# A change to a kernel

A Trainium2 kernel in raw Bass. Each change is traced through the code before it is run; then its result is given, and at the end why.

## The inputs

From the reference program:

~~~python
kernel_name = 'mk_flamingo_gated_d1_seqx_r4_81bc9b'
~~~

The reference program's inputs, by name, type and shape:

~~~text
x: float32 [4, 1024, 256]
ctx_1024: float32 [4, 154, 256]
g_xattn: float32 [1]
g_ffn: float32 [1]
L0_xattn_Wq: float32 [256, 256]
L0_xattn_bq: float32 [256]
L0_xattn_Wk: float32 [256, 256]
L0_xattn_bk: float32 [256]
L0_xattn_Wv: float32 [256, 256]
L0_xattn_bv: float32 [256]
L0_xattn_Wo: float32 [256, 256]
L0_xattn_bo: float32 [256]
L0_ffn_W1: float32 [256, 1024]
L0_ffn_b1: float32 [1024]
L0_ffn_W2: float32 [1024, 256]
L0_ffn_b2: float32 [256]
~~~

## The kernel

This version passes the check below. Parts that the changes do not touch are left out, as marked.

~~~python
import concourse.bass as bass
from concourse import mybir
from contextlib import ExitStack
B, T, S, D, F = 4, 1024, 154, 256, 1024
P = 128
TILES = 4
GROUP = TILES * P
GROUPS = B * T // GROUP
PER_BATCH = T // GROUP
KD = D // P
KF = F // P
HID_RING = 4
SR = S - P
TOPK = 32
ROUNDS = TOPK // 8
STEPS = 4 * ROUNDS + 1
SCALE = float(D) ** -0.5
EPS = 1e-5
WARM_UPS = 8
TAKEN = -3.4e38
PIECES = [(0, S), (S, B * S)]
def gated_block(nc, x, x_t, w_k, w_q, ctx_t, w_vo, small, w1, w2, out):
    f32, f32r = mybir.dt.float32, mybir.dt.float32r
    ALU, ACT = mybir.AluOpType, mybir.ActivationFunctionType
    stack = ExitStack()
    with stack:
        def sb(name, shape, dt=f32):
            return stack.enter_context(nc.sbuf_tensor(name, shape, dt))
        def bank(name):
            return stack.enter_context(nc.psum_tensor(name, [P, 512], f32))
        def sem(name):
            return stack.enter_context(nc.semaphore(name))
        with ExitStack() as early:
            def sb_early(name, shape, dt=f32):
                return early.enter_context(nc.sbuf_tensor(name, shape, dt))
            wk_in = sb_early("wk_in", [P, KD, D + 1])
            wq_in = sb_early("wq_in", [P, KD, D + 1])
# ... lines 38 to 45 left out
            w1_in = sb_early("w1_in", [P, KD, F])
        x2b = sb("x2b", [P, TILES, D])
        hid = sb("hid", [P, HID_RING, GROUP])
        hid_hi = sb("hid_hi", [P, KF, GROUP], f32r)
        hid_lo = sb("hid_lo", [P, KF, GROUP], f32r)
        w2_in = sb("w2_in", [P, KF, D])
        x_all = sb("x_all", [P, GROUPS, TILES * D])
        small_in = sb("small_in", [P, 2 + KF + 2 * D])
        wk_t, bk = wk_in[:, :, 0:D], wk_in[:, :, D:D + 1]
# ... lines 55 to 105 left out
        z_ps = [bank("z_ps0"), bank("z_ps1")]
        tr_ps = [bank("tr_ps0"), bank("tr_ps1")]
        sc_ps = [bank("sc_ps0"), bank("sc_ps1")]
        y_ps = [bank("y_ps0"), bank("y_ps1")]
        last_z_ps = z_ps + sc_ps
        k_ps = [z_ps, [y_ps[1], tr_ps[1]]]
        key_ps = [tr_ps, z_ps]
        k_loaded, q_loaded, vo_loaded, small_loaded = sem("k_loaded"), sem("q_loaded"), sem("vo_loaded"), sem("small_loaded")
        ctx_loaded = [sem("ctx_first_loaded"), sem("ctx_others_loaded")]
# ... lines 115 to 126 left out
        vals_ps_made, vals_copied = sem("vals_ps_made"), sem("vals_copied")
        first_biased, others_biased = sem("first_biased"), sem("others_biased")
        vals_hi_made, vals_lo_made = sem("vals_hi_made"), sem("vals_lo_made")
        rest_moved = sem("rest_moved")
        w1_hi_made, w2_hi_made, b2_made = sem("w1_hi_made"), sem("w2_hi_made"), sem("b2_made")
        w1_lo_made, w2_lo_made = sem("w1_lo_made"), sem("w2_lo_made")
        stats1_step, norm1_step = sem("stats1_step"), sem("norm1_step")
        xt_hi_made, xt_lo_made = sem("xt_hi_made"), sem("xt_lo_made")
        first_xt_hi_made, first_xt_lo_made = sem("first_xt_hi_made"), sem("first_xt_lo_made")
        scores_made, scaled_part, scaled_made = sem("scores_made"), sem("scaled_part"), sem("scaled_made")
        topk_step, probs_made = sem("topk_step"), sem("probs_made")
        picked_made, rest_copied, inv_made = sem("picked_made"), sem("rest_copied"), sem("inv_made")
        pt_ps_made, pt_hi_made, pt_lo_made, att_made = sem("pt_ps_made"), sem("pt_hi_made"), sem("pt_lo_made"), sem("att_made")
        x2_made, stats2_step, norm2_step, x2n_made = sem("x2_made"), sem("stats2_step"), sem("norm2_step"), sem("x2n_made")
        x2nt_ps_made, x2nt_hi_made, x2nt_lo_made = sem("x2nt_ps_made"), sem("x2nt_hi_made"), sem("x2nt_lo_made")
        z_made, hid_made, hid_hi_made = sem("z_made"), sem("hid_made"), sem("hid_hi_made")
        hid_lo_made, last_lo_made = sem("hid_lo_made"), sem("last_lo_made")
        x2b_made, ffn_made, y_made, y_stored = sem("x2b_made"), sem("ffn_made"), sem("y_made"), sem("y_stored")
        vector_waited, pool_waited = sem("vector_waited"), sem("pool_waited")
        def above_zero(count):
            return not isinstance(count, int) or count > 0
        def apart(eng, waited, index):
            if not isinstance(index, int):
                eng.sem_inc(waited, 1)
        def sweep(eng, turn):
            turn(None, None, 0)
            turn(0, None, 1)
            turn(1, 0, 2)
            with eng.Fori(2, GROUPS - 1) as i:
                turn(i, i - 1, i + 1)
            turn(GROUPS - 1, GROUPS - 2, None)
            turn(None, GROUPS - 1, None)
        block = stack.enter_context(nc.Block())
        @block.sync
        def _(sp):
            def load_xt(i):
                if isinstance(i, int) and i == 1:
                    sp.wait_ge(first_xt_lo_made, 2)
                else:
                    sp.wait_ge(xt_lo_made, i - 1)
                sp.dma_start(xt_in[:], x_t[bass.ds(i, 1)].rearrange("a p k n -> p (a k) n")).then_inc(xt_loaded, 16)
            def load_x(i):
                sp.wait_ge(x_loaded, 16 * i)
                sp.dma_start(x_all[:, bass.ds(i, 1), :], x[bass.ds(i, 1)].rearrange("a p n -> p a n")).then_inc(x_loaded, 16)
            def store(i):
                for p in range(2):
                    cols = slice(2 * p * D, 2 * (p + 1) * D)
                    sp.wait_ge(y_made, 2 * i + p + 1)
                    sp.dma_start(out[bass.ds(i, 1), :, cols].rearrange("a p n -> p a n"),
                                 y[:, 2 * p:2 * p + 2, :].rearrange("p j d -> p (j d)").unsqueeze(1)).then_inc(y_stored, 16)
            sp.dma_start(wk_in[:], w_k).then_inc(k_loaded, 16)
            sp.dma_start(wq_in[:], w_q).then_inc(q_loaded, 16)
            sp.dma_start(x_all[:, 0, :], x[0]).then_inc(x_loaded, 16)
            sp.dma_start(xt_in[:], x_t[0]).then_inc(xt_loaded, 16)
            sp.dma_start(wvo_in[:], w_vo).then_inc(vo_loaded, 16)
            sp.dma_start(small_in[:], small).then_inc(small_loaded, 16)
            sp.dma_start(ctx_in[:, :, S:B * S], ctx_t[:, :, S:B * S]).then_inc(ctx_loaded[1], 16)
            sp.dma_start(w1_in[:], w1).then_inc(w1_loaded, 16)
            load_xt(1)
            sp.dma_start(w2_in[:], w2).then_inc(w2_loaded, 16)
            load_x(1)
            load_x(2)
            load_xt(2)
            sp.wait_ge(others_biased, 1)
            for b in range(1, B):
                for r in range(3):
                    sp.dma_start(stacked[32 * r:32 * (r + 1), b - 1, :], values[32 * (b - 1):32 * b, B + 1, :]).then_inc(rest_moved, 16)
            load_x(3)
            load_xt(3)
            store(0)
            with sp.Fori(4, GROUPS) as i:
                load_x(i)
                load_xt(i)
                store(i - 3)
            with sp.Fori(GROUPS - 3, GROUPS) as i:
                store(i)
            sp.wait_ge(y_stored, 2 * 16 * GROUPS)
        @block.tensor
        def _(pe):
            mm = pe.matmul
            def warm_up():
                pe.wait_ge(vector_zeroed, 1)
                for _ in range(WARM_UPS):
                    mm(y_ps[0][:, 0:P], ones[:], ones[:], start=True, stop=True)
            def project_keys(h, m):
                lo, hi = PIECES[h]
                if h == 0 and m == 0:
                    pe.wait_ge(k_loaded, 16)
                if m == 0:
                    pe.wait_ge(ctx_loaded[h], 16)
                for k in range(KD):
                    last = mm(k_ps[h][m][:, 0:hi - lo], wk_t[:, k, m * P:(m + 1) * P], ctx_in[:, k, lo:hi],
                              start=k == 0, stop=k == KD - 1)
                last.then_inc(k_proj_ps_made, 1)
            def fold_keys(h, m):
                lo, hi = PIECES[h]
                if h == 1:
                    pe.wait_ge(vals_copied, 2)
                if h == 0:
                    pe.wait_ge(wq_step, 3 * KD)
                for k in range(KD):
                    pe.wait_ge(k_proj_made, KD * h + k + 1)
                    last = mm(key_ps[h][m][:, 0:hi - lo], wq[:, k, m * P:(m + 1) * P], k_proj[:, k, lo:hi],
                              start=k == 0, stop=k == KD - 1)
                last.then_inc(keys_ps_made, 1)
            def bias_scores(h):
                lo, hi = PIECES[h]
                if h == 0:
                    pe.wait_ge(wide_made, 1)
                else:
                    pe.wait_ge(sbias_made, 1)
                for k in range(KD):
                    last = mm(y_ps[1][:, 0:hi - lo], bq_wide[:, k, :], k_proj[:, k, lo:hi], start=k == 0, stop=k == KD - 1)
                last.then_inc(sbias_ps_made, 1)
            def fold_values(m):
                pe.wait_ge(vo_loaded, 16)
                for k in range(KD):
                    last = mm(z_ps[m][:, 0:D], wv[:, k, m * P:(m + 1) * P], wo_t[:, k, :], start=k == 0, stop=k == KD - 1)
                last.then_inc(wvo_ps_made, 1)
            def fold_value_bias():
                pe.wait_ge(wide_made, 2)
                for k in range(KD):
                    last = mm(y_ps[0][:, 0:D], bv_wide[:, k, :], wo_t[:, k, :], start=k == 0, stop=k == KD - 1)
                last.then_inc(wvo_ps_made, 1)
            def values_of(n):
# ... lines 252 to 283 left out
            def transpose_picked(a, p):
                if isinstance(a, int) and a == 0 and p == 0:
                    pe.wait_ge(consts_made, 1)
                pe.wait_ge(rest_copied, 2 * a + p + 1)
                if above_zero(2 * (a - 1) + p + 1):
                    pe.wait_ge(x2nt_lo_made, 2 * (a - 1) + p + 1)
                for c in range(2):
                    for t in range(2):
                        last = pe.transpose(tr_ps[p][:, (2 * c + t) * P:(2 * c + t + 1) * P],
                                            picked[:, 2 * p + t, c * P:(c + 1) * P], ident[:])
                last.then_inc(pt_ps_made, 1)
            def attend(a, p):
                pe.wait_ge(pt_lo_made, 4 * a + 2 * p + 2)
                if p == 0:
                    pe.wait_ge(vals_lo_made, 2 if isinstance(a, int) and a < PER_BATCH else 4)
                    if above_zero(2 * (a - 1)):
                        pe.wait_ge(y_made, 2 * (a - 1))
                else:
                    pe.wait_ge(x2_made, TILES * a + 2)
                b = a // PER_BATCH
                for t in range(2):
                    dst = y_ps[0][:, t * D:(t + 1) * D]
                    rows = slice(t * P, (t + 1) * P)
                    hi, lo, rest = (v[:, bass.ds(b, 1), :].rearrange("p o d -> p (o d)") for v in (vals_hi, vals_lo, vals_rest))
                    mm(dst, pt_hi[:, 0, rows], hi, start=True, stop=False)
                    mm(dst, pt_hi[:, 0, rows], lo, start=False, stop=False)
                    mm(dst, pt_lo[:, rows], hi, start=False, stop=False)
                    last = mm(dst, pt_hi[0:96, 1, rows], rest[0:96], start=False, stop=True)
                last.then_inc(att_made, 1)
            def transpose_x2n(a, p):
                pe.wait_ge(x2n_made, TILES * a + 2 * p + 2)
                pe.wait_ge(pt_lo_made, 4 * a + 2 * p + 2)
                for k in range(KD):
                    for t in range(2):
                        last = pe.transpose(tr_ps[p][:, (2 * k + t) * P:(2 * k + t + 1) * P],
                                            x2n[:, 2 * p + t, k * P:(k + 1) * P], ident[:])
                last.then_inc(x2nt_ps_made, 1)
            def ffn_in(g, c, banks):
                if c == 0:
                    pe.wait_ge(x2nt_lo_made, 2 * g + 2)
                if above_zero(KF * g + c - len(banks) + 1):
                    pe.wait_ge(hid_made, KF * g + c - len(banks) + 1)
                dst = banks[c % len(banks)]
                cols = slice(c * P, (c + 1) * P)
                for k in range(KD):
                    mm(dst[:], w1_hi[:, k, cols], x2nt_hi[:, k, :], start=k == 0, stop=False)
                    mm(dst[:], w1_hi[:, k, cols], x2nt_lo[:, k, :], start=False, stop=False)
                    last = mm(dst[:], w1_lo[:, k, cols], x2nt_hi[:, k, :], start=False, stop=k == KD - 1)
                last.then_inc(z_made, 1)
            def ffn_out(a, g, j):
                dst = y_ps[1 - j // 2][:, (j % 2) * D:(j % 2 + 1) * D]
                rows = slice(j * P, (j + 1) * P)
                if j == 0:
                    if isinstance(g, int) and g == 0:
                        pe.wait_ge(w2_lo_made, 1)
                    if above_zero(2 * g - 1):
                        pe.wait_ge(y_made, 2 * g - 1)
                    pe.wait_ge(hid_hi_made, KF * g + KF - 1)
                if j == 2:
                    pe.wait_ge(x2_made, TILES * (g + 1 if a is None else a + 1))
                    if above_zero(2 * g):
                        pe.wait_ge(y_made, 2 * g)
                for c in range(KF):
                    if j == 0 and c == KF - 1:
                        pe.wait_ge(hid_hi_made, KF * g + KF)
                    mm(dst, hid_hi[:, c, rows], w2_hi[:, c, :], start=c == 0, stop=False)
                    mm(dst, hid_hi[:, c, rows], w2_lo[:, c, :], start=False, stop=False)
                for c in range(KF):
                    if j == 0 and c == 0:
                        pe.wait_ge(hid_lo_made, (KF - 1) * (g + 1))
                    if j == 0 and c == KF - 1:
                        pe.wait_ge(last_lo_made, g + 1)
                    last = mm(dst, hid_lo[:, c, rows], w2_hi[:, c, :], start=False, stop=c == KF - 1)
                if j % 2:
                    last.then_inc(ffn_made, 1)
            def first_turn():
                fold_values(0)
                fold_values(1)
                fold_value_bias()
                values_of(0)
                values_of(1)
                scores(0, 1)
                project_keys(1, 0)
                transpose_picked(0, 0)
                project_keys(1, 1)
                fold_keys(1, 0)
                attend(0, 0)
                fold_keys(1, 1)
                transpose_picked(0, 1)
                bias_scores(1)
                attend(0, 1)
                scores(1, 0)
                transpose_x2n(0, 0)
                values_of(2)
                values_of(3)
                values_of(4)
                transpose_x2n(0, 1)
                values_of(5)
                scores(1, 1)
                pe.wait_ge(w1_lo_made, KD)
                pe.wait_ge(sbias_made, 2)
                pe.wait_ge(other_keys_lo_made, 1)
                pe.wait_ge(vals_copied, B + 2)
            def turn(a, g, n):
                if a is None and g is None:
                    scores(n, 0)
                    return
                if g is None:
                    first_turn()
                    return
                banks = last_z_ps if a is None else z_ps
                ffn_in(g, 0, banks)
                if a is not None and above_zero(g):
                    scores(a, 1)
                ffn_in(g, 1, banks)
                ffn_in(g, 2, banks)
                if a is not None:
                    transpose_picked(a, 0)
                ffn_in(g, 3, banks)
                ffn_in(g, 4, banks)
                if a is not None:
                    attend(a, 0)
                ffn_in(g, 5, banks)
                ffn_in(g, 6, banks)
                if a is not None:
                    transpose_picked(a, 1)
                ffn_in(g, 7, banks)
                ffn_out(a, g, 0)
                if a is not None:
                    attend(a, 1)
                ffn_out(a, g, 1)
                if n is not None:
                    scores(n, 0)
                if a is not None:
                    transpose_x2n(a, 0)
                ffn_out(a, g, 2)
                if a is not None:
                    transpose_x2n(a, 1)
                ffn_out(a, g, 3)
# ... lines 423 to 431 left out
        def _(act):
            func = act.activation
            act.dma_start(ctx_in[:, :, 0:S], ctx_t[:, :, 0:S]).then_inc(ctx_loaded[0], 16)
            def copy_k(h, m):
                lo, hi = PIECES[h]
                act.wait_ge(k_proj_ps_made, KD * h + m + 1)
                func(k_proj[:, m, lo:hi], k_ps[h][m][:, 0:hi - lo], ACT.Identity, bias=bk[:, m, :]).then_inc(k_proj_made, 1)
            def first_keys_to_hi():
                for m in range(KD):
                    act.wait_ge(keys_ps_made, m + 1)
                    func(keys[:, m, 0:S], tr_ps[m][:, 0:S], ACT.Copy).then_inc(keys_hi_made, 1)
            def other_keys_to_hi(m):
                act.wait_ge(keys_ps_made, KD + m + 1)
                func(keys_f32[:, m, :], z_ps[m][:, 0:(B - 1) * S], ACT.Copy).then_inc(keys_copied, 1)
                func(keys_by_batch[:, m, 1:B, 0, :], z_ps[m][:, 0:(B - 1) * S].rearrange("p (b s) -> p b s", s=S),
                     ACT.Copy).then_inc(keys_hi_made, 1)
            def copy_score_bias(h):
                lo, hi = PIECES[h]
                act.wait_ge(sbias_ps_made, h + 1)
                func(score_bias[:, lo:hi], y_ps[1][:, 0:hi - lo], ACT.Copy).then_inc(sbias_made, 1)
            def take_tanh():
                act.wait_ge(small_loaded, 16)
                func(tanh_g[:], small_in[:, 0:2], ACT.Tanh).then_inc(tanh_made, 1)
            def fold_wvo():
                act.wait_ge(tanh_made, 1)
                for m in range(KD):
                    act.wait_ge(wvo_ps_made, m + 1)
                    func(wvo[:, m, :], z_ps[m][:, 0:D], ACT.Identity, scale=tanh_g[:, 0:1]).then_inc(wvo_made, 1)
            def scale_bv():
                act.wait_ge(wvo_ps_made, 3)
                func(vo_part[:, 0, :], y_ps[0][:, 0:D], ACT.Identity, scale=tanh_g[:, 0:1]).then_inc(bv_scaled, 1)
            def copy_values(n):
                act.wait_ge(vals_ps_made, n + 1)
                func(values[:, n, :], z_ps[n % 2][:, 0:D], ACT.Copy).then_inc(vals_copied, 1)
            def first_values_to_hi():
                act.wait_ge(first_biased, 1)
                func(vals_hi[:, 0, :], values[:, 0, :], ACT.Copy).then_inc(vals_hi_made, 1)
                func(vals_rest[:, 0, :], values[:, 1, :], ACT.Copy).then_inc(vals_hi_made, 1)
            def other_values_to_hi():
                act.wait_ge(others_biased, 1)
                func(vals_hi[:, 1:B, :], values[:, 2:B + 1, :], ACT.Copy).then_inc(vals_hi_made, 1)
                act.wait_ge(rest_moved, 16 * 3 * (B - 1))
                func(vals_rest[0:96, 1:B, :], stacked[:], ACT.Copy).then_inc(vals_hi_made, 1)
            def w1_to_hi(k):
                act.wait_ge(w1_loaded, 16)
                func(w1_hi[:, k, :], w1_in[:, k, :], ACT.Copy).then_inc(w1_hi_made, 1)
            def w2_to_hi():
                act.wait_ge(w2_loaded, 16)
                func(w2_hi[:], w2_in[:], ACT.Identity, scale=tanh_g[:, 1:2]).then_inc(w2_hi_made, 1)
            def first_xt_to_hi(p):
                act.wait_ge(xt_loaded, 16)
                rows = slice(2 * p * P, 2 * (p + 1) * P)
                func(xt_hi[:, :, rows], xt_in[:, :, rows], ACT.Copy).then_inc(first_xt_hi_made, 1)
            def xt_to_hi(n):
                act.wait_ge(xt_loaded, 16 * (n + 1))
                act.wait_ge(scores_made, 2 * n)
                func(xt_hi[:], xt_in[:], ACT.Copy).then_inc(xt_hi_made, 1)
            def exps(a, p):
                for t in range(2):
                    j = 2 * p + t
                    act.wait_ge(topk_step, (2 * a + p) * STEPS + 3)
                    func(probs[:, j, :], score[:, j, :], ACT.Exp, bias=neg_max[:, j:j + 1], scale=SCALE).then_inc(probs_made, 1)
            def pt_to_hi(a, p):
                act.wait_ge(pt_ps_made, 2 * a + p + 1)
                if above_zero(2 * a + p):
                    act.wait_ge(att_made, 2 * a + p)
                func(pt_hi[:], tr_ps[p][:].rearrange("p (k c) -> p k c", k=2), ACT.Copy).then_inc(pt_hi_made, 1)
            def x2nt_to_hi(a, p):
                act.wait_ge(x2nt_ps_made, 2 * a + p + 1)
                func(x2nt_hi[:, :, 2 * p * P:2 * (p + 1) * P], tr_ps[p][:].rearrange("p (k c) -> p k c", k=KD),
                     ACT.Copy).then_inc(x2nt_hi_made, 1)
            def relu(g, c, banks):
                act.wait_ge(z_made, KF * g + c + 1)
                if c >= HID_RING:
                    act.wait_ge(hid_lo_made, (KF - 1) * g + c - HID_RING + 1)
                elif c < HID_RING - 1 and above_zero(g):
                    act.wait_ge(hid_lo_made, (KF - 1) * (g - 1) + c + KF - HID_RING + 1)
                elif above_zero(g):
                    act.wait_ge(last_lo_made, g)
                func(hid_hi[:, c, :], banks[c % len(banks)][:], ACT.Relu, bias=b1[:, c:c + 1]).then_inc(hid_hi_made, 1)
                func(hid[:, c % HID_RING, :], banks[c % len(banks)][:], ACT.Relu, bias=b1[:, c:c + 1]).then_inc(hid_made, 1)
            def first_turn():
                copy_score_bias(0)
                take_tanh()
                fold_wvo()
                scale_bv()
                exps(0, 0)
                w1_to_hi(0)
                copy_values(0)
                copy_values(1)
                w1_to_hi(1)
                copy_k(1, 0)
                pt_to_hi(0, 0)
                first_values_to_hi()
                copy_k(1, 1)
                exps(0, 1)
                xt_to_hi(1)
                other_keys_to_hi(0)
                pt_to_hi(0, 1)
                other_keys_to_hi(1)
                copy_score_bias(1)
                w2_to_hi()
                x2nt_to_hi(0, 0)
                copy_values(2)
                copy_values(3)
                copy_values(4)
                x2nt_to_hi(0, 1)
                copy_values(5)
            def turn(a, g, n):
                if a is None and g is None:
                    copy_k(0, 0)
                    copy_k(0, 1)
                    first_xt_to_hi(0)
                    first_keys_to_hi()
                    first_xt_to_hi(1)
                    return
                if a is not None and g is None:
                    first_turn()
                    return
                if a is not None:
                    exps(a, 0)
                banks = last_z_ps if a is None else z_ps
                relu(g, 0, banks)
                if n is not None:
                    xt_to_hi(n)
                relu(g, 1, banks)
                relu(g, 2, banks)
                if a is not None:
                    pt_to_hi(a, 0)
                    exps(a, 1)
                for c in range(3, 6):
                    relu(g, c, banks)
                relu(g, 6, banks)
                if a is not None:
                    pt_to_hi(a, 1)
                relu(g, 7, banks)
                if isinstance(g, int) and g == 0:
                    other_values_to_hi()
                if a is not None:
                    x2nt_to_hi(a, 0)
                    x2nt_to_hi(a, 1)
            sweep(act, turn)
        @block.vector
        def _(dve):
            def prepare_keys():
                nc.vector.memset(ones[:], 1.0).then_inc(vector_zeroed, 1)
                dve.wait_ge(q_loaded, 16)
                for k in range(KD):
                    nc.vector.bn_stats(wq_stats[:, k, :], wq[:, k, :]).then_inc(wq_step, 1)
                for k in range(KD):
                    dve.wait_ge(wq_step, k + 1)
                    nc.vector.bn_aggr(wq_mean[:, k, :], wq_stats[:, k, :]).then_inc(wq_step, 1)
                for k in range(KD):
                    dve.wait_ge(wq_step, KD + k + 1)
                    nc.vector.tensor_scalar(wq[:, k, :], wq[:, k, :], wq_mean[:, k, 0:1], None, ALU.subtract).then_inc(wq_step, 1)
                dve.wait_ge(vector_zeroed, 1)
                for k in range(KD):
                    last = nc.vector.tensor_scalar(bq_wide[:, k, :], ones[:], bq[:, k, :], None, ALU.mult)
                last.then_inc(wide_made, 1)
            def first_keys_to_lo():
                for m in range(KD):
                    dve.wait_ge(keys_hi_made, m + 1)
                    nc.vector.tensor_tensor(keys[:, m, S:2 * S], tr_ps[m][:, 0:S], keys[:, m, 0:S], ALU.subtract).then_inc(keys_lo_made, 1)
            def widen_bv():
                dve.wait_ge(vo_loaded, 16)
                for k in range(KD):
                    last = nc.vector.tensor_scalar(bv_wide[:, k, :], ones[:], bv[:, k, :], None, ALU.mult)
                last.then_inc(wide_made, 1)
            def w2_to_lo():
                dve.wait_ge(w2_hi_made, 1)
                nc.vector.scalar_tensor_tensor(w2_lo[:], w2_in[:], tanh_g[:, 1:2], w2_hi[:], ALU.mult,
                                               ALU.subtract).then_inc(w2_lo_made, 1)
            def stats_x(n):
                dve.wait_ge(x_loaded, 16 * (n + 1))
                if above_zero(2 * n):
                    dve.wait_ge(norm1_step, 2 * n)
                apart(dve, vector_waited, n)
                for j in range(TILES):
                    rows = x_all[:, bass.ds(n, 1), j * D:(j + 1) * D].rearrange("p o d -> p (o d)")
                    nc.vector.bn_stats(stats1[:, j, :], rows).then_inc(stats1_step, 1)
                for j in range(TILES):
                    dve.wait_ge(stats1_step, 2 * TILES * n + j + 1)
                    apart(dve, vector_waited, n)
                    nc.vector.bn_aggr(mv1[:, j, :], stats1[:, j, :]).then_inc(stats1_step, 1)
            def first_xt_to_lo(p):
                dve.wait_ge(first_xt_hi_made, p + 1)
                rows = slice(2 * p * P, 2 * (p + 1) * P)
                nc.vector.tensor_tensor(xt_lo[:, :, rows], xt_in[:, :, rows], xt_hi[:, :, rows],
                                        ALU.subtract).then_inc(first_xt_lo_made, 1)
            def scale_scores(a, p):
# ... lines 622 to 625 left out
                for t in range(2):
# ... lines 627 to 629 left out
                    nc.vector.scalar_tensor_tensor(score[:, j, :], sc_ps[t][:, S:2 * S], norm1[:, 1, j:j + 1],
                                                   score_bias[:, bass.ds(at, S)], ALU.mult, ALU.add).then_inc(scaled_part, 1)
                for t in range(2):
                    j = 2 * p + t
                    dve.wait_ge(scaled_part, TILES * a + j + 1)
                    apart(dve, vector_waited, a)
                    nc.vector.scalar_tensor_tensor(score[:, j, :], sc_ps[t][:, 0:S], norm1[:, 1, j:j + 1],
                                                   score[:, j, :], ALU.mult, ALU.add).then_inc(scaled_made, 1)
            def topk_round(a, p, r):
                done = (2 * a + p) * STEPS
                at = 0 if r == 0 else 4 * r + 1
                for t in range(2):
                    j = 2 * p + t
                    if r == 0:
                        dve.wait_ge(scaled_made, TILES * a + j + 1)
                    else:
                        dve.wait_ge(topk_step, done + at - 1 + t)
                    apart(dve, vector_waited, a)
                    nc.vector.max(top[:, j, 8 * r:8 * r + 8], score[:, j, :] if r == 0 else left[:, j, :]).then_inc(topk_step, 1)
                if r == 0:
                    dve.wait_ge(topk_step, done + 2)
                    nc.vector.tensor_scalar(neg_max[:, 2 * p:2 * p + 2], top[:, 2 * p:2 * p + 2, 0], -SCALE, None,
                                            ALU.mult).then_inc(topk_step, 1)
                for t in range(2):
                    j = 2 * p + t
                    dve.wait_ge(topk_step, done + at + 1 + t)
                    apart(dve, vector_waited, a)
                    nc.vector.match_replace(left[:, j, :], top[:, j, 8 * r:8 * r + 8], score[:, j, :] if r == 0 else left[:, j, :],
                                            TAKEN).then_inc(topk_step, 1)
            def pick(a, p):
                for t in range(2):
                    j = 2 * p + t
                    dve.wait_ge(topk_step, (2 * a + p) * STEPS + STEPS - 1 + t)
                    dve.wait_ge(probs_made, TILES * a + j + 1)
                    nc.vector.scalar_tensor_tensor(picked[:, j, 0:S], left[:, j, :], TAKEN, probs[:, j, :], ALU.is_equal, ALU.mult,
                                                   accum_out=denom[:, j:j + 1]).then_inc(picked_made, 1)
            def copy_rest(a, p):
                dve.wait_ge(picked_made, TILES * a + 2 * p + 2)
                if isinstance(a, int) and a == 0 and p == 0:
                    dve.wait_ge(pool_zeroed, 5)
                rest = picked[:, 2 * p:2 * p + 2, P:2 * P].rearrange("p j (r c) -> p j r c", c=32)
                nc.vector.tensor_copy(rest[:, :, 1:3, 0:SR], rest[:, :, 0:1, 0:SR].to_broadcast([P, 2, 2, SR])).then_inc(rest_copied, 1)
            def invert(a, p):
                dve.wait_ge(picked_made, TILES * a + 2 * p + 2)
                nc.vector.reciprocal(inv_denom[:, 2 * p:2 * p + 2], denom[:, 2 * p:2 * p + 2]).then_inc(inv_made, 1)
            def pt_to_lo(a, p):
                dve.wait_ge(pt_hi_made, 2 * a + p + 1)
                nc.vector.tensor_tensor(pt_lo[:], tr_ps[p][:, 0:2 * P], pt_hi[:, 0, :], ALU.subtract).then_inc(pt_lo_made, 1)
                nc.vector.tensor_tensor(pt_hi[32:64, 1, :], tr_ps[p][32:64, 2 * P:4 * P], pt_hi[32:64, 1, :],
                                        ALU.subtract).then_inc(pt_lo_made, 1)
            def residual(a, p):
                dve.wait_ge(att_made, 2 * a + p + 1)
                dve.wait_ge(inv_made, 2 * a + p + 1)
                if above_zero(2 * (a - 1) + p + 1):
                    dve.wait_ge(x2b_made, 2 * (a - 1) + p + 1)
                apart(dve, vector_waited, a)
                for t in range(2):
                    j = 2 * p + t
                    rows = x_all[:, bass.ds(a, 1), j * D:(j + 1) * D].rearrange("p o d -> p (o d)")
                    nc.vector.scalar_tensor_tensor(x2[:, j, :], y_ps[0][:, t * D:(t + 1) * D], inv_denom[:, j:j + 1], rows,
                                                   ALU.mult, ALU.add).then_inc(x2_made, 1)
                for t in range(2):
                    j = 2 * p + t
                    dve.wait_ge(x2_made, TILES * a + j + 1)
                    nc.vector.bn_stats(stats2[:, j, :], x2[:, j, :]).then_inc(stats2_step, 1)
                for t in range(2):
                    j = 2 * p + t
                    dve.wait_ge(stats2_step, 2 * TILES * a + 4 * p + t + 1)
                    apart(dve, vector_waited, a)
                    nc.vector.bn_aggr(mv2[:, j, :], stats2[:, j, :]).then_inc(stats2_step, 1)
            def x2nt_to_lo(a, p):
                dve.wait_ge(x2nt_hi_made, 2 * a + p + 1)
                cols = slice(2 * p * P, 2 * (p + 1) * P)
                nc.vector.tensor_tensor(x2nt_lo[:, :, cols], tr_ps[p][:].rearrange("p (k c) -> p k c", k=KD),
                                        x2nt_hi[:, :, cols], ALU.subtract).then_inc(x2nt_lo_made, 1)
            def last_hid_to_lo(g):
                dve.wait_ge(hid_hi_made, KF * g + KF)
                dve.wait_ge(hid_made, KF * g + KF)
                if above_zero(2 * g):
                    dve.wait_ge(ffn_made, 2 * g)
                nc.vector.tensor_tensor(hid_lo[:, KF - 1, :], hid[:, (KF - 1) % HID_RING, :], hid_hi[:, KF - 1, :],
                                        ALU.subtract).then_inc(last_lo_made, 1)
            def output(g, p):
                dve.wait_ge(ffn_made, 2 * g + p + 1)
                dve.wait_ge(x2b_made, 2 * g + 2)
                if above_zero(32 * g):
                    dve.wait_ge(y_stored, 32 * g)
                nc.vector.tensor_tensor(y[:, 2 * p:2 * p + 2, :], y_ps[1 - p][:].rearrange("p (j d) -> p j d", j=2),
                                        x2b[:, 2 * p:2 * p + 2, :], ALU.add).then_inc(y_made, 1)
            def first_turn():
                scale_scores(0, 0)
                for r in range(ROUNDS):
                    topk_round(0, 0, r)
                pick(0, 0)
                copy_rest(0, 0)
                invert(0, 0)
                scale_scores(0, 1)
                topk_round(0, 1, 0)
                pt_to_lo(0, 0)
                for r in range(1, ROUNDS):
                    topk_round(0, 1, r)
                pick(0, 1)
                copy_rest(0, 1)
                invert(0, 1)
                residual(0, 0)
                pt_to_lo(0, 1)
                stats_x(1)
                residual(0, 1)
                scale_scores(1, 0)
                x2nt_to_lo(0, 0)
                topk_round(1, 0, 0)
                x2nt_to_lo(0, 1)
                dve.wait_ge(sbias_made, 2)
            def turn(a, g, n):
                if a is None and g is None:
                    stats_x(n)
                    first_xt_to_lo(0)
                    first_keys_to_lo()
                    first_xt_to_lo(1)
                    widen_bv()
                    dve.wait_ge(sbias_made, 1)
                    return
                if a is not None and g is None:
                    first_turn()
                    return
                if a is not None and above_zero(g):
                    scale_scores(a, 0)
                    topk_round(a, 0, 0)
                if above_zero(g):
                    x2nt_to_lo(g, 1)
                if a is not None:
                    topk_round(a, 0, 1)
                    topk_round(a, 0, 2)
                if above_zero(g):
                    output(g - 1, 1)
                if a is not None:
                    topk_round(a, 0, 3)
                    pick(a, 0)
                    copy_rest(a, 0)
                    invert(a, 0)
                    scale_scores(a, 1)
                    topk_round(a, 1, 0)
                    topk_round(a, 1, 1)
                    pt_to_lo(a, 0)
                    topk_round(a, 1, 2)
                    topk_round(a, 1, 3)
                    pick(a, 1)
                    copy_rest(a, 1)
                    invert(a, 1)
                    if isinstance(g, int) and g == 0:
                        w2_to_lo()
                    residual(a, 0)
                    pt_to_lo(a, 1)
                last_hid_to_lo(g)
                if n is not None:
                    stats_x(n)
                if a is not None:
                    residual(a, 1)
                output(g, 0)
                if a is not None:
                    x2nt_to_lo(a, 0)
                else:
                    output(g, 1)
            prepare_keys()
            sweep(dve, turn)
        @block.gpsimd
        def _(pool):
            def prepare():
                nc.gpsimd.memset(ident[:], 0.0).then_inc(pool_zeroed, 1)
                nc.gpsimd.memset(first_rest[:], 0.0).then_inc(pool_zeroed, 1)
                nc.gpsimd.memset(other_rest[:], 0.0).then_inc(pool_zeroed, 1)
                nc.gpsimd.memset(neg_half[:], -0.5).then_inc(pool_zeroed, 1)
                nc.gpsimd.memset(picked[:], 0.0).then_inc(pool_zeroed, 1)
                pool.wait_ge(pool_zeroed, 5)
                nc.gpsimd.affine_select(out=ident[:], in_=ident[:], compare_op=ALU.not_equal, fill=1.0, base=0,
                                        pattern=[[-1, P]], channel_multiplier=1).then_inc(consts_made, 1)
            def stack_first_rest():
                pool.wait_ge(ctx_loaded[0], 16)
                for r in range(3):
                    for k in range(KD):
                        last = nc.gpsimd.tensor_copy(first_rest[:, k, 32 * r:32 * r + SR], ctx_in[:, k, P:S])
                    last.then_inc(rest_made, 1)
            def place_other_rests():
                pool.wait_ge(ctx_loaded[1], 16)
                for k in range(KD):
                    last = nc.gpsimd.tensor_copy(other_rest[:, k, 0:32 * (B - 1)].rearrange("p (b s) -> p b s", s=32)[:, :, 0:SR],
                                                 ctx_in[:, k, S:B * S].rearrange("p (b s) -> p b s", s=S)[:, :, P:S])
                last.then_inc(rest_made, 1)
            def other_keys_to_lo():
                pool.wait_ge(keys_copied, KD)
                pool.wait_ge(keys_hi_made, 2 * KD)
                nc.gpsimd.tensor_tensor(keys_by_batch[:, :, 1:B, 1, :], keys_f32[:].rearrange("p k (b s) -> p k b s", s=S),
                                        keys_by_batch[:, :, 1:B, 0, :], ALU.subtract).then_inc(other_keys_lo_made, 1)
            def scale_bo():
                pool.wait_ge(tanh_made, 1)
                nc.gpsimd.tensor_scalar(vo_part[:, 1, :], bo, tanh_g[:, 0:1], 1.0, ALU.mult, ALU.mult).then_inc(bo_scaled, 1)
            def add_value_bias():
                pool.wait_ge(bo_scaled, 1)
                pool.wait_ge(bv_scaled, 1)
                nc.gpsimd.tensor_tensor(vo_bias[:], vo_part[:, 0, :], vo_part[:, 1, :], ALU.add).then_inc(vo_bias_made, 1)
                pool.wait_ge(vo_bias_made, 1)
                pool.wait_ge(vals_copied, 2)
                wide = vo_bias[:].unsqueeze(1).to_broadcast([P, 2, D])
                nc.gpsimd.tensor_tensor(values[:, 0:2, :], values[:, 0:2, :], wide, ALU.add).then_inc(first_biased, 1)
            def bias_other_values():
                pool.wait_ge(vals_copied, B + 2)
                wide = vo_bias[:].unsqueeze(1).to_broadcast([P, B, D])
                nc.gpsimd.tensor_tensor(values[:, 2:B + 2, :], values[:, 2:B + 2, :], wide, ALU.add).then_inc(others_biased, 1)
            def first_values_to_lo():
                pool.wait_ge(vals_hi_made, 2)
                nc.gpsimd.tensor_tensor(vals_lo[:, 0, :], values[:, 0, :], vals_hi[:, 0, :], ALU.subtract).then_inc(vals_lo_made, 1)
                pool.wait_ge(vals_lo_made, 1)
                nc.gpsimd.tensor_tensor(vals_rest[64:96, 0, :], values[64:96, 1, :], vals_rest[64:96, 0, :],
                                        ALU.subtract).then_inc(vals_lo_made, 1)
                pool.wait_ge(vals_lo_made, 2)
            def other_values_to_lo():
                pool.wait_ge(vals_hi_made, 4)
                nc.gpsimd.tensor_tensor(vals_lo[:, 1:B, :], values[:, 2:B + 1, :], vals_hi[:, 1:B, :],
                                        ALU.subtract).then_inc(vals_lo_made, 1)
                pool.wait_ge(vals_lo_made, 3)
                nc.gpsimd.tensor_tensor(vals_rest[64:96, 1:B, :], stacked[64:96], vals_rest[64:96, 1:B, :],
                                        ALU.subtract).then_inc(vals_lo_made, 1)
                pool.wait_ge(vals_lo_made, 4)
            def w1_to_lo(k):
                pool.wait_ge(w1_hi_made, k + 1)
                nc.gpsimd.tensor_tensor(w1_lo[:, k, :], w1_in[:, k, :], w1_hi[:, k, :], ALU.subtract).then_inc(w1_lo_made, 1)
            def scale_b2():
                pool.wait_ge(tanh_made, 1)
                for t in range(2):
                    nc.gpsimd.tensor_scalar(b2_pair[:, t, :], b2, tanh_g[:, 1:2], 1.0, ALU.mult, ALU.mult).then_inc(b2_made, 1)
            def xt_to_lo(n):
                pool.wait_ge(xt_hi_made, n)
                nc.gpsimd.tensor_tensor(xt_lo[:], xt_in[:], xt_hi[:], ALU.subtract).then_inc(xt_lo_made, 1)
            def rstd_x(n):
                pool.wait_ge(stats1_step, 2 * TILES * (n + 1))
                if above_zero(TILES * n):
                    pool.wait_ge(scaled_made, TILES * n)
                apart(pool, pool_waited, n)
                nc.gpsimd.tensor_scalar(norm1[:, 0, :], mv1[:, :, 1], EPS, 1.0, ALU.add, ALU.mult).then_inc(norm1_step, 1)
                pool.wait_ge(norm1_step, 2 * n + 1)
                nc.gpsimd.tensor_tensor(norm1[:, 1, :], norm1[:, 0, :], neg_half[:], ALU.pow).then_inc(norm1_step, 1)
            def normalise_x2(a, p):
                cols = slice(2 * p, 2 * p + 2)
                pool.wait_ge(stats2_step, 2 * TILES * a + 4 * p + 4)
                apart(pool, pool_waited, a)
                nc.gpsimd.tensor_scalar(norm2[:, 0, cols], mv2[:, cols, 1], EPS, 1.0, ALU.add, ALU.mult).then_inc(norm2_step, 1)
                nc.gpsimd.tensor_scalar(norm2[:, 1, cols], mv2[:, cols, 0], -1.0, 0.0, ALU.mult, ALU.add).then_inc(norm2_step, 1)
                pool.wait_ge(norm2_step, 6 * a + 3 * p + 1)
                nc.gpsimd.tensor_tensor(norm2[:, 2, cols], norm2[:, 0, cols], neg_half[:, 0:2], ALU.pow).then_inc(norm2_step, 1)
                pool.wait_ge(norm2_step, 6 * a + 3 * p + 3)
                if above_zero(2 * (a - 1) + p + 1):
                    pool.wait_ge(x2nt_ps_made, 2 * (a - 1) + p + 1)
                apart(pool, pool_waited, a)
                for t in range(2):
                    j = 2 * p + t
                    nc.gpsimd.tensor_scalar(x2n[:, j, :], x2[:, j, :], norm2[:, 1, j:j + 1], norm2[:, 2, j:j + 1],
                                            ALU.add, ALU.mult).then_inc(x2n_made, 1)
            def add_b2(g, p):
                if above_zero(2 * (g - 1) + p + 1):
                    pool.wait_ge(y_made, 2 * (g - 1) + p + 1)
                pool.wait_ge(x2_made, TILES * g + 2 * p + 2)
                pair = slice(2 * p, 2 * p + 2)
                nc.gpsimd.tensor_tensor(x2b[:, pair, :], x2[:, pair, :], b2_pair[:], ALU.add).then_inc(x2b_made, 1)
            def hid_to_lo(g, c):
                pool.wait_ge(hid_hi_made, KF * g + c + 1)
                pool.wait_ge(hid_made, KF * g + c + 1)
                if above_zero(2 * g):
                    pool.wait_ge(ffn_made, 2 * g)
                nc.gpsimd.tensor_tensor(hid_lo[:, c, :], hid[:, c % HID_RING, :], hid_hi[:, c, :], ALU.subtract).then_inc(hid_lo_made, 1)
            def first_turn():
                place_other_rests()
                scale_b2()
                add_value_bias()
                w1_to_lo(0)
                first_values_to_lo()
                w1_to_lo(1)
                xt_to_lo(1)
                normalise_x2(0, 0)
                rstd_x(1)
                normalise_x2(0, 1)
                other_keys_to_lo()
                bias_other_values()
                add_b2(0, 0)
            def turn(a, g, n):
                if a is None and g is None:
                    rstd_x(n)
                    stack_first_rest()
                    scale_bo()
                    return
                if a is not None and g is None:
                    first_turn()
                    return
                add_b2(g, 1)
                for c in range(KF - 1):
                    hid_to_lo(g, c)
                if n is not None:
                    xt_to_lo(n)
                if a is not None:
                    normalise_x2(a, 0)
                if n is not None:
                    rstd_x(n)
                if a is not None:
                    normalise_x2(a, 1)
                    add_b2(a, 0)
                if isinstance(g, int) and g == 0:
                    other_values_to_lo()
            prepare()
            sweep(pool, turn)
def kernel(x, ctx_1024, g_xattn, g_ffn, L0_xattn_Wq, L0_xattn_bq, L0_xattn_Wk, L0_xattn_bk, L0_xattn_Wv, L0_xattn_bv,
           L0_xattn_Wo, L0_xattn_bo, L0_ffn_W1, L0_ffn_b1, L0_ffn_W2, L0_ffn_b2):
    import numpy as np
    import concourse.bacc as bacc
    from concourse.bass_utils import run_bass_kernel_spmd
    def by_partition(a):
        a = np.asarray(a)
        return a.reshape(-1, P, a.shape[-1]).transpose(1, 0, 2)
    def column(v):
        return by_partition(np.asarray(v)[:, None])
    def everywhere(v):
        v = np.asarray(v)
        return np.broadcast_to(v, (P, v.size))
# ... lines 951 to 965 left out
    args = [nc.dram_tensor(k, v.shape, mybir.dt.float32, kind="ExternalInput").ap() for k, v in arrays.items()]
    out = nc.dram_tensor("out", (GROUPS, P, TILES * D), mybir.dt.float32, kind="ExternalOutput").ap()
# ... lines 968 to 971 left out
~~~

## The check

Each version is built for the chip and then run in the instruction-level simulator with its race detector on. The run must end, and the outputs must be finite and agree with the reference within bounds. A version can fail by a data race, a semaphore race, a deadlock, NaN or inf, wrong values, a read of memory that it has not written, or a refusal by the build. The simulator fills memory that was never written with NaN and refuses most reads of bytes that still belong to an earlier tile.

## Change 1, to the kernel above

~~~diff
--- before.py
+++ after.py
@@ -16,7 +16,7 @@
 STEPS = 4 * ROUNDS + 1
 SCALE = float(D) ** -0.5
 EPS = 1e-5
-WARM_UPS = 8
+WARM_UPS = 7
 TAKEN = -3.4e38
 PIECES = [(0, S), (S, B * S)]
 def gated_block(nc, x, x_t, w_k, w_q, ctx_t, w_vo, small, w1, w2, out):
@@ -142,6 +142,7 @@
         z_made, hid_made, hid_hi_made = sem("z_made"), sem("hid_made"), sem("hid_hi_made")
         hid_lo_made, last_lo_made = sem("hid_lo_made"), sem("last_lo_made")
         x2b_made, ffn_made, y_made, y_stored = sem("x2b_made"), sem("ffn_made"), sem("y_made"), sem("y_stored")
+        last_y_made = sem("last_y_made")
         vector_waited, pool_waited = sem("vector_waited"), sem("pool_waited")
         def above_zero(count):
             return not isinstance(count, int) or count > 0
@@ -168,12 +169,11 @@
             def load_x(i):
                 sp.wait_ge(x_loaded, 16 * i)
                 sp.dma_start(x_all[:, bass.ds(i, 1), :], x[bass.ds(i, 1)].rearrange("a p n -> p a n")).then_inc(x_loaded, 16)
-            def store(i):
-                for p in range(2):
-                    cols = slice(2 * p * D, 2 * (p + 1) * D)
-                    sp.wait_ge(y_made, 2 * i + p + 1)
-                    sp.dma_start(out[bass.ds(i, 1), :, cols].rearrange("a p n -> p a n"),
-                                 y[:, 2 * p:2 * p + 2, :].rearrange("p j d -> p (j d)").unsqueeze(1)).then_inc(y_stored, 16)
+            def store(i, p):
+                cols = slice(2 * p * D, 2 * (p + 1) * D)
+                sp.wait_ge(y_made, 2 * i + p + 1)
+                sp.dma_start(out[bass.ds(i, 1), :, cols].rearrange("a p n -> p a n"),
+                             y[:, 2 * p:2 * p + 2, :].rearrange("p j d -> p (j d)").unsqueeze(1)).then_inc(y_stored, 16)
             sp.dma_start(wk_in[:], w_k).then_inc(k_loaded, 16)
             sp.dma_start(wq_in[:], w_q).then_inc(q_loaded, 16)
             sp.dma_start(x_all[:, 0, :], x[0]).then_inc(x_loaded, 16)
@@ -193,14 +193,21 @@
                     sp.dma_start(stacked[32 * r:32 * (r + 1), b - 1, :], values[32 * (b - 1):32 * b, B + 1, :]).then_inc(rest_moved, 16)
             load_x(3)
             load_xt(3)
-            store(0)
+            store(0, 0)
+            store(0, 1)
             with sp.Fori(4, GROUPS) as i:
                 load_x(i)
                 load_xt(i)
-                store(i - 3)
-            with sp.Fori(GROUPS - 3, GROUPS) as i:
-                store(i)
-            sp.wait_ge(y_stored, 2 * 16 * GROUPS)
+                store(i - 3, 0)
+                store(i - 3, 1)
+            with sp.Fori(GROUPS - 3, GROUPS - 1) as i:
+                store(i, 0)
+                store(i, 1)
+            store(GROUPS - 1, 0)
+            for t in range(2):
+                sp.wait_ge(last_y_made, t + 1)
+                sp.dma_start(out[GROUPS - 1, :, (2 + t) * D:(3 + t) * D], y[:, 2 + t, :]).then_inc(y_stored, 16)
+            sp.wait_ge(y_stored, 16 * (2 * GROUPS + 1))
         @block.tensor
         def _(pe):
             mm = pe.matmul
@@ -331,7 +338,10 @@
                     last = mm(dst[:], w1_lo[:, k, cols], x2nt_hi[:, k, :], start=False, stop=k == KD - 1)
                 last.then_inc(z_made, 1)
             def ffn_out(a, g, j):
-                dst = y_ps[1 - j // 2][:, (j % 2) * D:(j % 2 + 1) * D]
+                if a is None and j == TILES - 1:
+                    dst = tr_ps[0][:, 0:D]
+                else:
+                    dst = y_ps[1 - j // 2][:, (j % 2) * D:(j % 2 + 1) * D]
                 rows = slice(j * P, (j + 1) * P)
                 if j == 0:
                     if isinstance(g, int) and g == 0:
@@ -354,8 +364,7 @@
                     if j == 0 and c == KF - 1:
                         pe.wait_ge(last_lo_made, g + 1)
                     last = mm(dst, hid_lo[:, c, rows], w2_hi[:, c, :], start=False, stop=c == KF - 1)
-                if j % 2:
-                    last.then_inc(ffn_made, 1)
+                last.then_inc(ffn_made, 1)
             def first_turn():
                 fold_values(0)
                 fold_values(1)
@@ -552,7 +561,7 @@
                     exps(a, 0)
                 banks = last_z_ps if a is None else z_ps
                 relu(g, 0, banks)
-                if n is not None:
+                if n is not None and above_zero(g):
                     xt_to_hi(n)
                 relu(g, 1, banks)
                 relu(g, 2, banks)
@@ -561,6 +570,8 @@
                     exps(a, 1)
                 for c in range(3, 6):
                     relu(g, c, banks)
+                if n is not None and not above_zero(g):
+                    xt_to_hi(n)
                 relu(g, 6, banks)
                 if a is not None:
                     pt_to_hi(a, 1)
@@ -705,12 +716,12 @@
             def last_hid_to_lo(g):
                 dve.wait_ge(hid_hi_made, KF * g + KF)
                 dve.wait_ge(hid_made, KF * g + KF)
-                if above_zero(2 * g):
-                    dve.wait_ge(ffn_made, 2 * g)
+                if above_zero(TILES * g):
+                    dve.wait_ge(ffn_made, TILES * g)
                 nc.vector.tensor_tensor(hid_lo[:, KF - 1, :], hid[:, (KF - 1) % HID_RING, :], hid_hi[:, KF - 1, :],
                                         ALU.subtract).then_inc(last_lo_made, 1)
             def output(g, p):
-                dve.wait_ge(ffn_made, 2 * g + p + 1)
+                dve.wait_ge(ffn_made, TILES * g + 2 * p + 2)
                 dve.wait_ge(x2b_made, 2 * g + 2)
                 if above_zero(32 * g):
                     dve.wait_ge(y_stored, 32 * g)
@@ -740,6 +751,13 @@
                 topk_round(1, 0, 0)
                 x2nt_to_lo(0, 1)
                 dve.wait_ge(sbias_made, 2)
+            def last_outputs():
+                g = GROUPS - 1
+                dve.wait_ge(x2b_made, 2 * g + 2)
+                dve.wait_ge(y_stored, 32 * g)
+                for t in range(2):
+                    dve.wait_ge(ffn_made, TILES * g + 2 + t + 1)
+                    nc.vector.tensor_tensor(y[:, 2 + t, :], (y_ps[0], tr_ps[0])[t][:, 0:D], x2b[:, 2 + t, :], ALU.add).then_inc(last_y_made, 1)
             def turn(a, g, n):
                 if a is None and g is None:
                     stats_x(n)
@@ -789,7 +807,7 @@
                 if a is not None:
                     x2nt_to_lo(a, 0)
                 else:
-                    output(g, 1)
+                    last_outputs()
             prepare_keys()
             sweep(dve, turn)
         @block.gpsimd
@@ -893,8 +911,8 @@
             def hid_to_lo(g, c):
                 pool.wait_ge(hid_hi_made, KF * g + c + 1)
                 pool.wait_ge(hid_made, KF * g + c + 1)
-                if above_zero(2 * g):
-                    pool.wait_ge(ffn_made, 2 * g)
+                if above_zero(TILES * g):
+                    pool.wait_ge(ffn_made, TILES * g)
                 nc.gpsimd.tensor_tensor(hid_lo[:, c, :], hid[:, c % HID_RING, :], hid_hi[:, c, :], ALU.subtract).then_inc(hid_lo_made, 1)
             def first_turn():
                 place_other_rests()
~~~

### Trace

1. The hunks in order.
 - `WARM_UPS` 8→7: matmuls into `y_ps[0][:, 0:P]`.
 - New semaphore `last_y_made`.
 - SP: `store(i)` becomes `store(i, p)`; group 7's second half becomes two DMAs of `y[:, 2 + t, :]`, and the final wait becomes `16 * (2 * GROUPS + 1)`.
 - PE `ffn_out`: in the last turn j=3 goes to `tr_ps[0][:, 0:D]`; `ffn_made` rises for every j.
 - ACT: `xt_to_hi(n)` for g=0 moves behind relu 5.
 - DVE: `last_hid_to_lo` and `output` count `ffn_made` in fours; new `last_outputs` replaces `output(g, 1)` in the last turn.
 - Pool: `hid_to_lo` counts `ffn_made` in fours.

2. Constants: GROUPS = 4·1024/512 = 8, TILES = 4, KF = 8, PER_BATCH = 2. `sweep` runs turn(None,None,0), (0,None,1), (1,0,2), a loop i=2..6 as (i,i−1,i+1), then (7,6,None) and (None,7,None).

3. Warm-up. The seven matmuls each use `start=True, stop=True` and carry no increment, so no count depends on eight. The next user of `y_ps[0]` is `fold_value_bias`, which starts its own group on the same engine. Closed.

4. `ffn_made` on PE. Group g now adds 4, one on the last matmul of each j. The Trainium skill's TensorE page states that MATMULs start and complete in program order, so value 4g+j+1 means tiles 0..j of group g are complete. `output(g, p)` waits `TILES * g + 2 * p + 2`: g=0 gives 2 and 4; g=3 gives 14 and 16; g=7, p=0 gives 30. For p=0 that covers j=0,1 (bank `y_ps[1]`), for p=1 j=2,3 (bank `y_ps[0]`), as `y_ps[1 - p]` reads. `hid_to_lo` and `last_hid_to_lo` wait 4g, meaning all of group g−1: 4 for g=1, 28 for g=7. In the loop g is a register expression, for which `above_zero` returns True and the wait value is linear. Is there a printed waiter still counting in twos? The three users named are the only ones printed. `scores`, `values_of` and part of `scale_scores` are left out; nothing is assumed about them.

5. The new target `tr_ps[0]`. With a None and g=7, j=3 starts with `start=c == 0` on `tr_ps[0][:, 0:D]`, 256 fp32 columns within one bank. Can an ACT or DVE read of that bank still be running? Its last readers are `x2nt_to_hi(7, 0)` on ACT and `x2nt_to_lo(7, 0)` on DVE, the latter waiting `x2nt_hi_made` 15. PE's `ffn_in(7, 0, ...)` waits `x2nt_lo_made, 2 * g + 2` = 16, which includes the increments of `x2nt_to_lo(7, 0)` and `(7, 1)`. The earlier `pt_to_hi(7, 0)` and `pt_to_lo(7, 0)` precede these on their engines, and `transpose_x2n` waited for `pt_lo_made`. No transpose follows in the last turn, as a is None, and `last_z_ps` is `z_ps + sc_ps`, which excludes `tr_ps`. That wait orders the write after every reader.

6. Accumulation in the last turn. j=2 writes `y_ps[0][:, 0:D]` after waiting `x2_made` 32 and `y_made` 14 (`2 * g`). The first covers the residual reads of group 7; the second covers `output(6, 1)`, the reader of `y_ps[0]`. j=3 opens its own group in another bank, so neither `start` touches the other's partial sum. All 16+8 matmuls of j=3 accumulate in the same columns.

7. `last_outputs`. t=0 waits `ffn_made` 4·7+3 = 31 and reads `y_ps[0][:, 0:D]`; PE may then be writing j=3, in `tr_ps[0]`. Would that be a bank conflict? It would have been in the old placement, where j=3 shared `y_ps[0]`; now the banks differ. t=1 waits 32 and reads `tr_ps[0][:, 0:D]`, which j=3 filled. The tuple `(y_ps[0], tr_ps[0])[t]` matches the PE choice. Each instruction has one PSUM input and one SBUF input, both fp32 with shape [128, 256], into SBUF: legal on VectorE.

8. `x2b[:, 2 + t, :]` is written by `add_b2(7, 1)`, which raises `x2b_made` to 16; `last_outputs` waits 2·7+2 = 16. `add_b2(7, 1)` itself waits `y_made` 14 and `x2_made` 32, both reached before group 7's outputs.

9. The `y` buffer. `last_outputs` overwrites `y[:, 2:4]`, last read by store(6, 1). It waits `y_stored` 32·7 = 224 = 14 DMAs × 16. Could store(7, 0)'s increments fill in for an unfinished store(6, 1)? store(7, 0) needs `y_made` 15, made by `output(7, 0)`, and that instruction stood behind the same wait for 224 on the same engine. At that point only 14 stores existed, so 224 means all landed; the repeated wait meets a condition already established. store(7, 0) reads `y[:, 0:2]`, disjoint from the new writes.

10. SP counts. Stores: (0,·), then i=4..7 gives groups 1..4, then Fori(5, 7) gives 5 and 6, then (7,0). That is 15 DMAs, plus two tile DMAs: 17 × 16 = 272, equal to `16 * (2 * GROUPS + 1)`. `y_made` ends at 14+1 = 15, and no printed wait asks for 16: `store(7, 0)` asks for 15, and `ffn_out`, `add_b2` and `attend` for at most 14. The tile DMA writes `out[7, :, 512:768]` and `[768:1024]`, shape [128, 256] against `y[:, 2 + t, :]`. Waits `last_y_made` 1 and 2 match two in-order increments from DVE; the DMA for t reads only tile 2+t. The destinations are disjoint from store(7, 0)'s columns 0:512.

11. The moved `xt_to_hi(2)` in turn (1,0,2). The guards are complementary: `above_zero(g)` for g≥1, otherwise the later place. It still runs once, waiting `xt_loaded` 48 and `scores_made` 4. Both `scores(1, 0)` and `scores(1, 1)` are in PE's first turn, and the load follows `xt_lo_made` 1 from Pool's first turn. Does anything ahead of it on ACT now need it? pt_to_hi(1,0), exps(1,1) and relu 3..5 depend on PE's transposes, `attend(1, 0)`, `ffn_in`, DVE's top-k and `hid_to_lo(0, 0..1)`. None waits for `xt_hi_made` 2. Its consumers in this turn are Pool's `xt_to_lo(2)`, after all seven `hid_to_lo`, and PE's `scores(2, 0)`, after `ffn_out(…, 1)`. On Pool, `hid_to_lo(0, 6)` needs relu 6, which follows `xt_to_hi(2)` and waits `hid_lo_made` 3, reached earlier. `load_xt(3)` waits for `xt_lo_made` 2 and precedes store(0, 0), as before; stats_x(2) uses `x_loaded`, not this chain. No cycle.

12. Tail liveness. DVE in the last turn: output(6, 1) at 28, hid 28, output(7, 0) at 30, then 31 and 32. PE j=2 needs `y_made` 14 from output(6, 1), which precedes them. PE j=0 needs `last_lo_made` 8, issued before output(7, 0). Nothing in PE waits for `last_outputs`.

13. Resources. One more semaphore is named; the printed ones are far below 256. No buffer is added.

14. Weighing. No fault was found. The riskiest new access is PE's write of j=3 into `tr_ps[0]` while ACT and DVE had read that bank; `pe.wait_ge(x2nt_lo_made, 2 * g + 2)` closes it. The remaining doubt is a hidden `ffn_made` wait in the omitted lines. The forecast is that the version passes.

Verdict before the run: it passes the check (chance of passing: 92 in 100).

### Result

The version passed the check.

## Why change 1 passed

A near version failed with a data race:

~~~text
PsumBankConflict: PSUM bank conflict (core 0): DVE READ(y_ps0) and the earlier PE WRITE(y_ps0) both use PSUM bank 6, partitions 0-31, and nothing orders them: the earlier instruction is PE instruction #1576 and engine DVE is only synchronized with PE instructions through #1557.
Prior Instruction I-1225 :  PE Matmult out=[dt.float32@y_ps0_set+256:[[512, 128], [1, 256]]] in=[dt.float32r@w2_hi_set+512:[[2048, 128], [1, 256]], dt.float32r@hid_lo_set+1408:[[4096, 128], [1, 128]]] start_tensor_calc=False stop_tensor_calc=False tile_size=(128, 128) tile_position=(0, 0) 
[cut]
~~~

From that version to this one:

~~~diff
--- before.py
+++ after.py
@@ -339,5 +339,8 @@
                 last.then_inc(z_made, 1)
             def ffn_out(a, g, j):
-                dst = y_ps[1 - j // 2][:, (j % 2) * D:(j % 2 + 1) * D]
+                if a is None and j == TILES - 1:
+                    dst = tr_ps[0][:, 0:D]
+                else:
+                    dst = y_ps[1 - j // 2][:, (j % 2) * D:(j % 2 + 1) * D]
                 rows = slice(j * P, (j + 1) * P)
                 if j == 0:
@@ -755,5 +758,5 @@
                 for t in range(2):
                     dve.wait_ge(ffn_made, TILES * g + 2 + t + 1)
-                    nc.vector.tensor_tensor(y[:, 2 + t, :], y_ps[0][:, t * D:(t + 1) * D], x2b[:, 2 + t, :], ALU.add).then_inc(last_y_made, 1)
+                    nc.vector.tensor_tensor(y[:, 2 + t, :], (y_ps[0], tr_ps[0])[t][:, 0:D], x2b[:, 2 + t, :], ALU.add).then_inc(last_y_made, 1)
             def turn(a, g, n):
                 if a is None and g is None:
~~~

The easiest place to break is the last turn, where DVE now drains tile 2 while PE still computes tile 3. Of the group's `ffn_out` work, `last_outputs` waits only for `ffn_made` 4·7+3 = 31 before its first read, of `y_ps[0][:, 0:D]`. PE is then free to run j=3.

The line that keeps this right is `dst = tr_ps[0][:, 0:D]` in `ffn_out`, matched by `(y_ps[0], tr_ps[0])[t]` on the reading side.

In the near version j=3 wrote the upper half of `y_ps[0]`. The message names that pair: a DVE read of `y_ps0` and PE instruction #1576, writing at `y_ps0_set+256`. Its operand `hid_lo_set+1408` is 2·512 + 3·128, so c=2, j=3. DVE was synchronized only through #1557. The gap of 19 fits the 19th of j=3's 24 matmuls, so #1557 is likely the last of j=2.

The rule is the bank, not the columns. The message states it for bank 6, and the Trainium skill's PSUM page says two engines in one bank and quadrant collide even at disjoint columns.

Moving j=3 is safe because `pe.wait_ge(x2nt_lo_made, 2 * g + 2)`, 16 at g=7, follows the last reads of `tr_ps[0]`.

On a chip. No chip run of this version is shown, and a pass in the simulator leaves that open.

The trace in hindsight. The forecast was right. Step 7 decided it, asking whether j=3 would conflict with the read at 31 and answering that the old placement would have; the near run shows exactly that. Step 5 supplied the other half, with the wait for 16.

Step 4 is false in one sentence: "The three users named are the only ones printed". `last_outputs` is a fourth printed waiter on `ffn_made`, at 31 and 32; step 7 counts it correctly.

The other counts hold on recount: 17·16 = 272 for the stores, `y_made` ending at 15, 224 before `y` is reused. The doubt in steps 4 and 14 about a hidden `ffn_made` wait in left-out lines is settled for the simulator by the pass.

To carry over. When a change lets a reader drain half of a PSUM bank before the other half is computed, check that the remaining matmuls go to a different bank or quadrant, or wait for that read, and that a new bank's earlier readers are waited for.
